# A change to a kernel

A Trainium2 kernel in raw Bass. Each change is traced through the code before it is run; then its result is given, and at the end why.

## The inputs

From the reference program:

~~~python
kernel_name = 'mk_seq_postln_d1_jaxref_r8_d602ba'
_drawn_inputs = setup_inputs
def setup_inputs(seed: int=0):
    np.random.seed(seed)
    _w = jnp.asarray
    def _L0_attn_setup():
        import jax, jax.numpy as jnp
        import numpy as np
        DIM = 128
        N_HEADS = 16
        B, T = (2, 256)
        key = jax.random.key(seed)
        ks = jax.random.split(key, 9)
        s = 1.0 / np.sqrt(DIM)
        return {'x': jax.random.normal(ks[0], (B, T, DIM), dtype=jnp.float32), 'Wq': jax.random.normal(ks[1], (DIM, DIM), dtype=jnp.float32) * s, 'bq': jnp.zeros((DIM,), dtype=jnp.float32), 'Wk': jax.random.normal(ks[2], (DIM, DIM), dtype=jnp.float32) * s, 'bk': jnp.zeros((DIM,), dtype=jnp.float32), 'Wv': jax.random.normal(ks[3], (DIM, DIM), dtype=jnp.float32) * s, 'bv': jnp.zeros((DIM,), dtype=jnp.float32), 'Wo': jax.random.normal(ks[4], (DIM, DIM), dtype=jnp.float32) * s, 'bo': jnp.zeros((DIM,), dtype=jnp.float32)}
    _L0_attn_in = _L0_attn_setup()
    def _L0_ffn_setup():
        import jax, jax.numpy as jnp
        import numpy as np
        B, S, D, E, F = (2, 128, 128, 14, 256)
        key = jax.random.key(seed)
        k0, k1, k2, k3 = jax.random.split(key, 4)
        h = jax.random.normal(k0, (B, S, D), jnp.float32)
        gate_w = jax.random.normal(k1, (E, D), jnp.float32) * 0.02
        w1 = jax.random.normal(k2, (E, D, F), jnp.float32) * (1.0 / np.sqrt(D).astype(np.float32))
        b1 = jnp.zeros((E, F), jnp.float32)
        w2 = jax.random.normal(k3, (E, F, D), jnp.float32) * (1.0 / np.sqrt(F).astype(np.float32))
        b2 = jnp.zeros((E, D), jnp.float32)
        return {'h': h, 'gate_w': gate_w, 'w1': w1, 'b1': b1, 'w2': w2, 'b2': b2}
    _L0_ffn_in = _L0_ffn_setup()
    _d = {'L0_attn_x': _L0_attn_in['x'], 'L0_attn_Wq': _L0_attn_in['Wq'], 'L0_attn_bq': _L0_attn_in['bq'], 'L0_attn_Wk': _L0_attn_in['Wk'], 'L0_attn_bk': _L0_attn_in['bk'], 'L0_attn_Wv': _L0_attn_in['Wv'], 'L0_attn_bv': _L0_attn_in['bv'], 'L0_attn_Wo': _L0_attn_in['Wo'], 'L0_attn_bo': _L0_attn_in['bo'], 'L0_ffn_gate_w': _L0_ffn_in['gate_w'], 'L0_ffn_w1': _L0_ffn_in['w1'], 'L0_ffn_b1': _L0_ffn_in['b1'], 'L0_ffn_w2': _L0_ffn_in['w2'], 'L0_ffn_b2': _L0_ffn_in['b2']}
    _x0 = _d['L0_attn_x']
    _d['L0_attn_x'] = jax.random.normal(jax.random.fold_in(jax.random.key(seed), 1), (8, 512, 128), dtype=_x0.dtype)
    del _x0
    return _d
def setup_inputs(seed=0):
    import zlib
    import numpy as np
    out = dict(_drawn_inputs(seed))
    spreads = {'L0_attn_bq': (0.0, 0.63),
     'L0_attn_bk': (0.0, 0.8),
     'L0_attn_bv': (0.0, 0.1),
     'L0_attn_bo': (0.0, 0.1),
     'L0_ffn_b1': (0.0, 0.348),
     'L0_ffn_b2': (0.0, 0.1)}
    factors = {}
    for name, (base, spread) in spreads.items():
        noise = np.random.default_rng([zlib.crc32(name.encode()), seed]).standard_normal(out[name].shape)
        drawn = base * np.exp(spread * noise) if base else spread * noise
        out[name] = jnp.asarray(drawn.astype(out[name].dtype))
    for name, factor in factors.items():
        out[name] = (out[name] * factor).astype(out[name].dtype)
    return out
~~~

## The kernel

This version passes the check below. Parts that the changes do not touch are left out, as marked.

~~~python
from contextlib import ExitStack
import concourse.bass as bass
from concourse import mybir
ALU = mybir.AluOpType
ACT = mybir.ActivationFunctionType
AX = mybir.AxisListType
F32 = mybir.dt.float32
F32R = mybir.dt.float32r
BF16 = mybir.dt.bfloat16
I32 = mybir.dt.int32
U32 = mybir.dt.uint32
def post_ln_attention_moe(nc, x, xT, WqT, bq, WkT, bk, WvT, bv, WoT, bo, gateT, w1, b1T, w2, b2, out):
    B, T, D = x.shape
    P = 128
    H = 16
    HD = D // H
    NQ = T // P
    NG = H // 4
    E, _, F = w1.shape
    FC = F // P
    NTOK = B * T
    TILES = NTOK // P
    TOPK = 2
    REG = NTOK + P
    ROW = D + 4
# ... lines 26 to 28 left out
    RING = 4
# ... lines 30 to 37 left out
    FULL = 32
# ... lines 39 to 44 left out
    NBANK = 10
    NUNIT = 5
    EB = NQ * E
    with ExitStack() as ctx:
# ... lines 49 to 63 left out
        DG = D + E
# ... lines 65 to 73 left out
        PER = NQ * TOPK * D
        side = sb("side", [P, 3 * PER])
        part = {n: side[:, T // 2 * at:T // 2 * (at + 1)].bitcast(BF16)
                for at, n in enumerate(("q_1", "q_2", "q_3", "k_1", "k_2", "k_3"))}
# ... lines 78 to 82 left out
        vst = sb("vst", [P, NQ, H, 48])
        nmax = sb("nmax", [P, NG, 16])
        nmrows = sb("nmrows", [P, 2, 32], BF16)
        probs = sb("probs", [P, 2, 2, 5 * T])
# ... lines 87 to 89 left out
        o_sb = sb("o_sb", [P, TB, 32])
# ... lines 91 to 100 left out
        x1s = [[sb(f"x1_{parity}_{choice}", [P, NQ, ROW]) for choice in ("first", "second")]
               for parity in ("even", "odd")]
        xr = sb("xr", [P, TILES * D])
# ... lines 104 to 110 left out
        rank = sb("rank", [P, NQ, E])
# ... lines 112 to 149 left out
        def fin_o(q):
            home = vst[:].rearrange("p i h w -> p (i h w)") if q < 3 else \
                side[:] if q < KNOWN else experts[:].rearrange("p e f -> p (e f)")
            at = (q % 3) * PER
# ... lines 154 to 164 left out
        psum = ctx.enter_context(nc.psum_tensor("psum", [P, 8, T], F32))
        ps_s = psum[:, 0:4, :].rearrange("p (s k) t -> p s k t", s=2)
        ps_t = psum[:, 4:6, :]
        ps_o = psum[:, 6, :]
        ps_m = psum[:, 7, :]
        S = {n: sem(n) for n in """
# ... lines 171 to 178 left out
            stats_ready aggr_ready vpe_ready rstd_ready moff_link moff_ready x1_ready x1_ids x1b_ready xr_copied
# ... lines 180 to 185 left out
        ITEMS = ("ot", "q", "k", "va", "vb", "on", "woa", "wob", "rk")
        filled = {n: sem(n + "_filled") for n in ITEMS if n not in ("ot", "on")}
        drained = {n: sem(n + "_drained") for n in ITEMS if n not in ("q", "k")}
        xs_loaded = [sem(f"xs_loaded_{r}") for r in range(STEP)]
        scattered = [sem(f"scattered_{parity}") for parity in ("even", "odd")]
        y_scattered = [sem(f"y_scattered_{r}") for r in range(STEP)]
# ... lines 192 to 234 stand in the diff
            return LINKS_POOL * min(b, KNOWN) + 2 * max(b - KNOWN, 0)
        def closing(b):
            return b == B - 1
        def last_group(b, c):
            return closing(b) and c == NG - 1
        def ahead(b, c, n):
            return b + (c + n) // NG, (c + n) % NG
        def owner(b, c, item):
# ... lines 243 to 262 stand in the diff
                body(b, b % 2)
        def multiply(eng, c):
            first = HD * (c - 1)
            eng.tensor_tensor(o_sb[:, :, first:first + 2 * HD].rearrange("p n (two d) -> p n two d", two=2),
                              ov[:].rearrange("p n (two w) -> p n two w", two=2)[:, :, :, 0:HD],
                              rz[:].unsqueeze(3).to_broadcast([P, TB, 2, HD]), ALU.mult).then_inc(S["o_ready"], 1)
        def lookup(engine, row, top, j):
            at = j if j < FULL else j - FULL
            _, found = nc.values_load_multi_w_load_instructions(
                tile_ei[j >= FULL][row:row + 1, at:at + LOOK], engines=(engine,), min_val=0, max_val=top,
# ... lines 273 to 283 left out
        def late(engine, j, n):
            first = j - lags(engine, j)[n]
# ... lines 286 to 306 left out
        def tile_live(j, count=NT):
            return 0 <= j < count
        def seg(g, j):
            h = g % 2
            at = {0: h * T, 1: 2 * T + h * T, 3: 2 * T + h * T + 3 * P, 2: 4 * T + h * 2 * P}[j]
            return at, T - P * j
        def pad_rows(eng, engine, first, end):
            eng.wait_ge(S["free_known"], 1)
            _, rows = nc.values_load_multi_w_load_instructions(
# ... lines 316 to 321 left out
        def _(sp):
# ... lines 323 to 350 left out
            def load_stacks(b, c, odd):
                if b == 0 and c == 0:
                    return
                if not (b == 0):
                    sp.wait_ge(S["st_filled"], (b - 1) * NBANK * NG + (c + 1) * NBANK)
# ... lines 356 to 363 left out
            def send_maxima(b, c):
                _, oc, n = owner(b, c, "m")
                sp.wait_ge(S["m_turned"], n + 1)
                if live(b):
                    sp.wait_ge(S["st_filled"], (b * NG + c) * NBANK + 1)
# ... lines 369 to 371 left out
            def store_part(b, name, n, odd):
# ... lines 373 to 378 left out
                first = 4 * HD if b == 0 else 0
                sp.dma_start(rows[first:P], part[f"{name}_{n}"][first:P, :].unsqueeze(1).to_broadcast(
                    [P - first, rows.shape[1], T])).then_inc(S[name + "_stored"], 16)
            def store_parts(b, name, odd):
                if name == "q" or not (b == 1):
                    for cc in range(NG):
                        taken = b if name == "q" else b - 1
                        if cc == 0:
                            taken = taken - 1
                        if not (taken == 0):
# ... lines 389 to 394 stand in the diff
                        found = lookup(mybir.EngineType.SP, 1, DUMP, j)
                    if j >= STEP:
                        sp.wait_ge(y_scattered[j % STEP], 16 * (j // STEP))
                    sp.dma_start(xs[:, j % STEP, :], xs_dram[bass.ds(found[(j - first) % LOOK], P), :]
                                 ).then_inc(xs_loaded[j % STEP], 16)
            def body(b, odd):
                for c in range(NG):
                    nb, ncg = ahead(b, c, 3)
                    if live(nb):
# ... lines 404 to 406 left out
                    if live(owner(b, c, "m")[0]):
# ... lines 408 to 423 left out
                    if c == 3 and live(b + 2):
                        store_parts(b + 2, "k", odd)
                    if c == 1 and live(b) and live(b + 1):
                        sp.wait_ge(filled["vb"], b + 1)
                        sp.dma_start(xTv_sb[:], xT[bass.ds(b + 1, 1)].rearrange("b d t -> (b d) t")
                                     ).then_inc(S["xTv_loaded"], 16)
                    if c == 2 and live(b):
                        if not (b == 0):
                            sp.wait_ge(S["xbo_ready"], b)
                        sp.dma_start(xb[:, :, 0:D], x[bass.ds(b, 1)].rearrange("b (i p) d -> p (b i) d", p=P)
                                     ).then_inc(S["x_loaded"], 16)
                    if c == 0 and b == B:
                        sp.wait_ge(S["tables_ready"], 1)
# ... lines 437 to 446 stand in the diff
            batches(body)
            load_tiles(STEP, STEP + OUT_FIRST)
# ... lines 449 to 467 left out
            sp.wait_ge(S["pv_filled"], NG * B)
# ... lines 469 to 486 left out
        def _(pool):
# ... lines 488 to 545 left out
            def positions(b, odd):
                pool.wait_ge(drained["rk"], b + 1)
                link, n = S["place_link"], placed_by(b)
                pool.tensor_tensor(placed[:], hot[:], rank[:].unsqueeze(1).to_broadcast([P, TOPK, NQ, E]), ALU.mult
                                   ).then_inc(link, 1)
                pool.wait_ge(link, n + 1)
                pool.tensor_tensor(placed[:, :, :, 0:7], placed[:, :, :, 0:7], placed[:, :, :, 7:E], ALU.add
                                   ).then_inc(link, 1)
                pool.wait_ge(link, n + 2)
                pool.tensor_tensor(placed[:, :, :, 0:3], placed[:, :, :, 0:3], placed[:, :, :, 3:6], ALU.add
                                   ).then_inc(link, 1)
                pool.wait_ge(link, n + 3)
                pool.tensor_tensor(placed[:, :, :, 0:1], placed[:, :, :, 0:1], placed[:, :, :, 1:2], ALU.add
                                   ).then_inc(link, 1)
                pool.tensor_tensor(placed[:, :, :, 2:3], placed[:, :, :, 2:3], placed[:, :, :, 6:7], ALU.add
                                   ).then_inc(link, 1)
                pool.wait_ge(link, n + 5)
                pool.tensor_tensor(posf[:].unsqueeze(3), placed[:, :, :, 0:1], placed[:, :, :, 2:3], ALU.add
                                   ).then_inc(link, 1)
                pool.wait_ge(link, n + LINKS_POOL)
                if not (b < 2):
                    pool.wait_ge(scattered[odd], (b - odd) * (NQ * TOPK * 8))
# ... lines 568 to 584 stand in the diff
                                    (4, pr[:, 2 * T:4 * T].rearrange("p (n t) -> p n t", t=T)[:, :, 3 * P:4 * P]),
                                    (5, pr[:, 4 * T:5 * T].rearrange("p (n t) -> p n t", t=2 * P)[:, :, 0:P])):
                                pool.wait_ge(S["exp_done"], n + 5 * p + upto)
                                pool.affine_select(out=view, in_=view, compare_op=ALU.is_ge, fill=0.0, base=0,
                                                   pattern=[[0, view.shape[1]], [1, P]], channel_multiplier=-1
                                                   ).then_inc(S["masked"], 1)
                            send_rows(b, c, p, odd)
                            if closing(b) and (c, p) == (2, 0):
                                place_ids(b - 1, 1 - odd)
                            if closing(b) and (c, p) in LAST["early"]:
                                send(b - 1, 1 - odd, LAST["early"][c, p])
                            if c == 0 and p == 0 and live(b - 1):
# ... lines 597 to 608 left out
            def scale_output(b, c):
                pairs = (b * NG + c) // 2
                pool.wait_ge(S["rz_ready"], pairs + 1)
                if c == 1 and b > 0:
                    pool.wait_ge(drained["on"], b)
                multiply(pool, c)
            def add_bias(b):
                pool.wait_ge(S["x_loaded"], 16 * (b + 1))
                if not (b == 0):
                    pool.wait_ge(drained["wob"], b)
                else:
                    pool.wait_ge(S["bo_folded"], 1)
                pool.wait_ge(drained["vb"], b + 1)
                pool.tensor_tensor(xbo[:], xb[:], bo_bc[:].unsqueeze(1).to_broadcast([P, NQ, DG]),
                                   ALU.add).then_inc(S["xbo_ready"], 1)
            def place_ids(b, odd):
# ... lines 625 to 628 left out
                for k in range(TOPK):
                    pool.tensor_copy(x1s[odd][k][:, :, D:D + 1].bitcast(I32), slot[:, k, :].unsqueeze(2)
                                     ).then_inc(S["x1_ids"], 1)
                pool.wait_ge(S["x1_ids"], TOPK * (b + 1))
                pool.tensor_scalar(slot[:], slot[:], float(T * TOPK), None, ALU.add).then_inc(S["slot_ready"], 1)
            def send_rows(b, c, p, odd):
# ... lines 635 to 642 stand in the diff
                    pool.wait_ge(S["x1_ids"], TOPK * (b + 1))
                    pool.wait_ge(S["x1b_ready"], b + 1)
                for n in these:
                    k, i = n // NQ, n % NQ
                    pool.indirect_dma_start(
                        xs_dram, bass.IndirectOffsetOnAxis(pos[:, odd, k, i:i + 1], 0), x1s[odd][k][:, i, :], None,
                        bounds_check=DUMP - 1).then_inc(scattered[odd], 16)
            def put_out(first, end):
                for j in range(first, end):
                    u = j % STEP
                    pool.wait_ge(S["y_copied"], j + 1)
                    pool.indirect_dma_start(
                        o_dram, bass.IndirectOffsetOnAxis(xs[:, u, D:D + 1].bitcast(I32), 0), y_sb[:, u, :], None,
# ... lines 656 to 658 left out
            def spread(n):
                these = SPREADS[n]
                at, count = these[0], len(these)
# ... lines 662 to 673 left out
        def _(act):
            def exp_bank(b, c, k):
                n = (b * NG + c) * NBANK + k
                act.wait_ge(S["st_filled"], n + 1)
                if k == 0 and not (b * NG + c < 2):
                    act.wait_ge(S["pv_first"], b * NG + c - 1)
                if k == 2 and not (b * NG + c < 2):
                    act.wait_ge(S["pv_filled"], b * NG + c - 1)
                p, kk = k // 5, k % 5
                act.activation(probs[:, c % 2, p, kk * T:(kk + 1) * T], ps_t[:, k % 2, :], ACT.Exp,
                               scale=SCALE).then_inc(S["exp_done"], 1)
# ... lines 685 to 695 left out
            def keep_values(b, item):
                first = 0 if item == "va" else 2
                halves = ps_m[:, 0:2 * DG].rearrange("p (i w) -> p i w", i=2)
                act.wait_ge(filled[item], b + 1)
# ... lines 700 to 703 left out
                if item == "va" and not (b == 0):
                    act.wait_ge(S["xbo_ready"], b)
                act.activation(xb[:, first:first + 2, D:DG], halves[:, :, D:DG], ACT.Copy
                               ).then_inc(drained[item], 1)
            def layernorm_rows(b, rows, odd):
                if not (b < 2):
                    act.wait_ge(scattered[odd], (b - odd) * (NQ * TOPK * 8))
                    act.wait_ge(S["xr_copied"], 16 * (b - 1))
                act.wait_ge(S["moff_ready"], b + 1)
                for i in rows:
                    act.activation(x1s[odd][0][:, i, 0:D], y[:, i, 0:D], ACT.Identity, bias=moff[:, i:i + 1],
                                   scale=rstd_of(b)[:, i:i + 1]).then_inc(S["x1_ready"], 1)
# ... lines 716 to 736 stand in the diff
                        if b == B and (c, k) == (0, 0):
                            act.wait_ge(S["iota_ready"], 7)
                            act.activation(hT_sb[:, 1, 0:1], tile_no[:], ACT.Gelu)
                        if b == B:
                            for j in TAIL["act"].get((c, k), ()):
# ... lines 742 to 757 left out
            def step(j):
# ... lines 759 to 764 left out
                if tile_live(j):
# ... lines 766 to 768 left out
                    for ch in range(FC):
                        last = act.activation(hT_sb[:, j % RING, P * ch:P * ch + P], psum[:, 2 + j % 2, P * ch:P * ch + P],
                                              ACT.Gelu, bias=expert(j)[:, B1_AT + ch:B1_AT + ch + 1])
                    last.then_inc(S["gelu_done"], 1)
# ... lines 773 to 787 left out
            def scale_rows(q, rows):
                for n in rows:
                    at = xr[:, q * T + P * n:q * T + P * n + P]
# ... lines 791 to 801 left out
        def _(pe):
            def columns(out, stationary, moving, **flags):
                for g in range(4):
                    last = pe.matmul(out[32 * g:32 * g + 32], stationary[:, 32 * g:32 * g + 32], moving,
                                     skip_group_check=True, **flags)
# ... lines 807 to 811 left out
            def score_unit(b, c, u):
# ... lines 813 to 823 left out
                for x in range(2):
                    bank = ps_s[:, (c + u) % 2, x, :]
                    for t, at in UNIT_PARTS[u]:
                        first, w = TWO * t + STRIP * x, TWO * t + STRIP * (x + 1)
# ... lines 828 to 831 left out
                    masked = TWO - STRIP * x
                    t, at = UNIT_PARTS[u][-1]
                    end = at + TWO * (t + 1)
# ... lines 835 to 840 left out
                    for g in range(4):
                        last = pe.matmul(diag_blocks[32 * g:32 * g + 32], bident[:, 0:STRIP],
                                         bmask[:, 0:len(UNIT_PARTS[u]), 0:masked], start=False, stop=True,
                                         skip_group_check=True)
                    last.then_inc(S["s_filled"], 1)
            def score_bank(b, c, k):
                n = (b * NG + c) * NBANK + k
                if k == 0:
                    pe.wait_ge(S["m_rows"], 32 * (b * NG + c + 1))
                if not (n < 2):
                    pe.wait_ge(S["exp_done"], n - 1)
                pair, kk = k // 5, k % 5
                for g in (2 * pair, 2 * pair + 1):
                    for j in range(NQ):
                        at, w = seg(g, j)
                        if at // T == kk:
                            last = columns(ps_t[:, k % 2, at % T:at % T + w],
                                           kst[:, c, g % 2, pair, P * j:P * j + P],
                                           qst[:, c, pair, P * j:T], start=True, stop=True)
                            if last_group(b, c):
# ... lines 861 to 886 stand in the diff
                    pe.wait_ge(S["wq_loaded" if name == "q" else "wk_loaded"], 16)
                pe.wait_ge(S["xT_loaded"], 16 * (b + 1))
                whole_or_columns(b, bank, (wq_sb if name == "q" else wk_sb)[:], xT_sb[:], True
                                 ).then_inc(filled[name], 1)
            def take_off(b, name, n, bank):
# ... lines 892 to 894 left out
                whole_or_columns(b, bank, nident[:], part[f"{name}_{n}"][:], False
                                 ).then_inc(S[name + "_left"], 1)
            def shared(b, c, k, item, odd):
                ob, oc, n = owner(b, c, item)
# ... lines 899 to 904 stand in the diff
                    pe.wait_ge(drained[prev[0]], prev[1])
                if item in ("q", "k"):
                    if item == "k" and b == 0:
                        pe.wait_ge(S["bo_folded"], 1)
                    project(ob, item, ps_m)
                    return
                halves = ps_m[:, 0:2 * DG].rearrange("p (i w) -> p i w", i=2)
                if item in ("va", "vb"):
                    if ob == 0 and item == "va":
                        pe.wait_ge(S["weights_loaded"], 16)
                    pe.wait_ge(S["xTv_loaded"], 16 * (ob + 1))
                    for n in range(2):
                        i = n if item == "va" else n + 2
                        last = columns(halves[:, n, :], xTv_sb[:, P * i:P * i + P], wv_sb[:], start=True, stop=True)
                if item in ("woa", "wob"):
                    if closing(ob) and item == "woa":
                        pe.wait_ge(S["tables_ready"], 1)
                    pe.wait_ge(drained["on"], ob + 1)
                    for n in range(2):
                        i = n if item == "woa" else n + 2
                        last = columns(halves[:, n, :], onT_sb[:, P * i:P * i + P], wo_sb[:], start=True, stop=True)
                if item == "rk":
                    if ob == 0:
                        pe.wait_ge(S["const_ready"], 4)
                    pe.wait_ge(S["hot_ready"], ob + 1)
                    columns(ps_m[:, 0:EB], tri[:], hotb[:].rearrange("p i e -> p (i e)"), start=True, stop=False)
                    for i in range(NQ):
                        behind = NQ - i
                        last = columns(ps_m[:, E * (i + 1):EB + E].rearrange("p (n e) -> p n e", e=E), ones[:],
                                       hotb[:, i:i + 1, :].to_broadcast([P, behind, E]), start=False,
                                       stop=(i == NQ - 1))
                last.then_inc(filled[item], 1)
            def body(b, odd):
                for c in range(NG):
                    sb_, sc_ = ahead(b, c, 2)
                    pb_, pc_ = ahead(b, c, -1)
                    if b == -1 and c == 2:
                        pe.wait_ge(S["st_zeroed"], 2)
                        pe.wait_ge(S["idents_ready"], 2)
# ... lines 944 to 950 stand in the diff
                        if live(b):
                            score_bank(b, c, k)
                        pv_at = PV_LAST if b == B else PV_AT
                        if k in pv_at and live(pb_):
                            pv(pb_, pc_, pv_at[k])
                        if (b, c) == (0, 2) and k in FOLD_AT:
                            fold(FOLD_AT[k])
                        if b == B:
                            for j in TAIL["pe"].get((c, k), ()):
# ... lines 960 to 970 stand in the diff
            def turn_table(n):
                if n == 0:
                    pe.wait_ge(drained["rk"], B - 1)
                    pe.wait_ge(S["first_link"], FIRST_STEPS)
                else:
                    pe.wait_ge(drained["rk"], B)
# ... lines 977 to 982 left out
            def fold(part):
                if part == 0:
                    pe.wait_ge(drained["vb"], 1)
# ... lines 986 to 988 left out
                if part == 1:
                    pe.wait_ge(S["w_turned_out"], 1)
                    pe.wait_ge(S["gate_centred"], 1)
                    for n in range(2):
                        last = pe.matmul(ps_m[:, E * n:E * n + E], turned_w[:, n, :], wv_sb[:, D:DG],
                                         start=True, stop=True)
                    last.then_inc(S["gate_folded"], 1)
# ... lines 996 to 1000 left out
            def step(j):
                first, second = late("pe", j, 0), late("pe", j, 1)
                if tile_live(j):
# ... lines 1004 to 1007 left out
                    else:
                        pe.wait_ge(S["s_reduced"], NUNIT * NG * B)
                        pe.wait_ge(S["experts_loaded"], 16 * 5)
                    pe.transpose(psum[:, j % 2, 0:P], xs[:, r, 0:D], ident[:]).then_inc(S["xsT_filled"], 1)
                if tile_live(first):
                    pe.wait_ge(S["xsT_copied"], first + 1)
                    pe.wait_ge(S["w_copied"], first + 1)
                    if first >= 2:
                        pe.wait_ge(S["gelu_done"], first - 1)
                    for ch in range(FC):
                        last = pe.matmul(psum[:, 2 + first % 2, P * ch:P * ch + P], expert(first)[:, P * ch:P * ch + P],
                                         xsT[:, first % RING, :], start=True, stop=True)
                    last.then_inc(S["h_filled"], 1)
                if tile_live(second):
# ... lines 1022 to 1032 left out
                    for ch in range(FC):
                        last = pe.matmul(y_bank(second), hT_sb[:, second % RING, P * ch:P * ch + P],
# ... lines 1035 to 1037 left out
            def warm_up():
                pe.wait_ge(S["scratch_src"], 4)
                for _ in range(5):
                    pe.matmul(ps_o, filler[:, 0, 0:P], filler[:, 0, 0:T], start=True, stop=True,
                              skip_group_check=True)
# ... lines 1043 to 1062 left out
            for n in (1, 2, 3):
                last = pick("q", n, 1, ps_t[:, 0, :])
# ... lines 1065 to 1095 left out
        def _(dve):
# ... lines 1097 to 1152 left out
            def reduce_unit(b, c, u):
# ... lines 1154 to 1156 left out
                for t, at in UNIT_PARTS[u]:
                    last = dve.tensor_reduce(nmax[:, c, 2 * t:2 * t + 2], ps[:, :, at:at + TWO * (t + 1)], AX.X,
                                             ALU.max, negate=True)
                last.then_inc(S["s_reduced"], 1)
            def normalise(b, c, by_dve):
                pairs = (b * NG + c) // 2
                dve.wait_ge(S["pv_filled"], b * NG + c + 1)
                if not (pairs < 1):
                    dve.wait_ge(S["o_ready"], pairs)
                dve.transpose(ov[:].rearrange("p n w -> p (n w)"), ps_o).then_inc(drained["ot"], 1)
                dve.wait_ge(drained["ot"], pairs + 1)
                halves = ov[:].rearrange("p n (two w) -> p n two w", two=2)
                dve.reciprocal(rz[:].unsqueeze(3), halves[:, :, :, HD:HD + 1]).then_inc(S["rz_ready"], 1)
                if by_dve:
                    dve.wait_ge(S["rz_ready"], pairs + 1)
                    multiply(dve, c)
            def turn_rows(b):
                if not (b == 0):
                    dve.wait_ge(filled["wob"], b)
                dve.wait_ge(S["o_ready"], NG // 2 * (b + 1))
                dve.transpose(onT_sb[:], o_sb[:].rearrange("p n w -> p (n w)")).then_inc(drained["on"], 1)
# ... lines 1178 to 1201 left out
            def last_bias():
                dve.wait_ge(S["x_loaded"], 16 * B)
                dve.wait_ge(drained["wob"], B - 1)
                dve.wait_ge(drained["vb"], B)
                dve.tensor_tensor(xbo[:], xb[:], bo_bc[:].unsqueeze(1).to_broadcast([P, NQ, DG]),
                                  ALU.add).then_inc(S["xbo_ready"], 1)
            def statistics(b, rows):
                dve.wait_ge(drained["woa" if rows[0] == 0 else "wob"], b + 1)
                for i in rows:
                    dve.bn_stats(st[:, i, :], y[:, i, 0:D]).then_inc(S["stats_ready"], 1)
# ... lines 1212 to 1214 left out
                    dve.bn_aggr(mv[:, i, :], st[:, i, :]).then_inc(S["aggr_ready"], 1)
            def shared(b, c, item, odd):
# ... lines 1217 to 1222 stand in the diff
                    halves = ps_m[:, 0:2 * DG].rearrange("p (i w) -> p i w", i=2)
                    dve.wait_ge(filled[item], ob + 1)
                    if item == "woa":
                        dve.wait_ge(S["xbo_ready"], ob + 1)
                        if not (ob == 0):
                            dve.wait_ge(S["lg_link"], ob)
                    dve.tensor_tensor(y[:, first:first + 2, :], halves, xbo[:, first:first + 2, :], ALU.add
                                      ).then_inc(done, 1)
                if item == "rk":
                    dve.wait_ge(filled["rk"], ob + 1)
                    dve.wait_ge(S["top_link"], NTOP * (ob + 1))
                    dve.tensor_tensor(rank[:], ps_m[:, 0:EB].rearrange("p (i e) -> p i e", i=NQ),
                                      nxt[:].unsqueeze(1).to_broadcast([P, NQ, E]), ALU.add
                                      ).then_inc(S["rank_link"], 1)
                    dve.wait_ge(S["rank_link"], ob + 1)
                    dve.tensor_tensor(nxt[:], nxt[:], ps_m[:, EB:EB + E], ALU.add).then_inc(done, 1)
            def logits(b):
                dve.wait_ge(drained["wob"], b + 1)
# ... lines 1241 to 1246 left out
            def top_part(b, part):
                link = S["top_link"]
                if part == 0:
                    dve.wait_ge(drained["woa"], b + 1)
                    dve.wait_ge(drained["wob"], b + 1)
                    for i in range(NQ):
                        dve.max(best[:, b * NQ + i, :], y[:, i, D:DG]).then_inc(link, 1)
                if part == 1:
                    for i in range(NQ):
                        top_wait(b, i + 1)
                        dve.max_index(best_at[:, i, :], best[:, b * NQ + i, :], y[:, i, D:DG]).then_inc(link, 1)
                if part == 2:
                    top_wait(b, 2 * NQ)
                    if not (b == 0):
                        dve.wait_ge(S["place_link"], placed_by(b - 1) + 1)
                    dve.tensor_tensor(hot[:], column[:].unsqueeze(1).to_broadcast([P, TOPK, NQ, E]),
                                      best_at[:, :, 0:TOPK].rearrange("p i k -> p k i").unsqueeze(3).to_broadcast(
                                          [P, TOPK, NQ, E]), ALU.is_equal).then_inc(link, 1)
                if part == 3:
                    top_wait(b, NTOP)
                    dve.tensor_tensor(hotb[:], hot[:, 0], hot[:, 1], ALU.add).then_inc(S["hot_ready"], 1)
                if part == 4 and b == B - 1:
                    dve.wait_ge(S["lg_link"], B)
                    dve.tensor_tensor(top_v[:], best[:, :, 0:TOPK], rstd[:].unsqueeze(2).to_broadcast([P, TILES, TOPK]),
                                      ALU.mult).then_inc(link, 1)
                    top_wait(b, NTOP + 1)
                    every = lgm[:].rearrange("p (t e) -> p t e", e=E)
                    dve.tensor_tensor(every, every, top_v[:, :, 0:1].to_broadcast([P, TILES, E]),
                                      ALU.subtract).then_inc(link, 1)
                    dve.tensor_tensor(dm[:], top_v[:, :, 1], top_v[:, :, 0], ALU.subtract).then_inc(link, 1)
            def counts():
                return dve.tensor_tensor(tabs[:, 0, :], nxt[:], reg0[:], ALU.subtract)
            def tiles(table, last_part):
# ... lines 1280 to 1347 left out
            def step(j):
# ... lines 1349 to 1352 left out
                if tile_live(y_of) and (j < TAIL_STEPS["dve"] or y_of >= TAIL_STEPS["dve"] - ADD_LAG):
                    if y_of == 0:
                        dve.wait_ge(S["pv_filled"], NG * B - 1)
# ... lines 1356 to 1358 left out
                if tile_live(j):
# ... lines 1360 to 1363 left out
                    if j == WR // 2:
                        dve.wait_ge(S["st_filled"], NBANK * NG * B)
# ... lines 1366 to 1380 left out
            def rank_part(b, part, odd):
                link, n = S["place_link"], placed_by(b)
                if part == 0:
                    dve.wait_ge(S["pos_ready"], b)
                    dve.wait_ge(drained["rk"], b + 1)
# ... lines 1386 to 1395 left out
            def body(b, odd):
                for c in range(NG):
# ... lines 1398 to 1400 left out
                    sb_, sc_ = ahead(b, c, 2)
                    for k in range(NBANK):
                        if k in UNIT_AT and live(sb_):
                            reduce_unit(sb_, sc_, UNIT_AT[k])
                            if UNIT_AT[k] == NUNIT - 1:
# ... lines 1406 to 1425 stand in the diff
                        if (c, k) == IDS_AT and b == B:
# ... lines 1427 to 1435 stand in the diff
                            for j in TAIL["dve"].get((c, k), ()):
# ... lines 1437 to 1443 stand in the diff
                            first_table(1)
                        if closing(b) and (c, k) == TABLE_AT[3]:
# ... lines 1446 to 1457 left out
            dve.wait_ge(S["xr_copied"], 16 * B)
            for q in range(B + 1):
# ... lines 1460 to 1464 left out
                if g >= 0:
# ... lines 1466 to 1468 left out
                    for n in range(NQ):
                        dve.bn_stats(fin_st[:, g % 2, n, :], xr[:, g * T + P * n:g * T + P * n + P]).then_inc(S["fin_moments"], 1)
# ... lines 1471 to 1519 left out
~~~

## The check

Each version is built for the chip and then run in the instruction-level simulator with its race detector on. The run must end, and the outputs must be finite and agree with the reference within bounds. A version can fail by a data race, a semaphore race, a deadlock, NaN or inf, wrong values, a read of memory that it has not written, or a refusal by the build. The simulator fills memory that was never written with NaN and refuses most reads of bytes that still belong to an earlier tile.

## Change 1, to the kernel above

~~~diff
--- before.py
+++ after.py
@@ -192,43 +192,52 @@
         o_loaded = [sem(f"o_loaded_{q}") for q in range(B)]
         out_stored = sem("out_stored")
         qk_loaded = [sem(f"qk_loaded_{c}") for c in range(NG)]
-        MISC = {
-            (0, 2): "q", (0, 9): "va",
-            (1, 1): "vb", (1, 3): "woa", (1, 5): "wob",
-            (2, 4): "rk", (3, 2): "k"}
-        PART_STEP = 2
+        PART_STEP = 3
         UNIT_AT = {1: 0, 3: 1, 5: 2, 7: 3, 9: 4}
         STRIP = 32
         TWO = 2 * STRIP
         UNIT_PARTS = ([(7, 0)], [(6, 0), (0, 7 * TWO)], [(5, 0), (1, 6 * TWO)], [(4, 0), (2, 5 * TWO)], [(3, 0)])
-        PV_AT = {4: (0,), 8: (1, 3, 2)}
-        PV_LAST = {6: (0,), 9: (1, 3, 2)}
+        PIECES = {"0a": (0, 0, T // 2), "0b": (0, T // 2, T), "1": (1, P, T), "3": (3, 3 * P, T), "2": (2, 2 * P, T)}
+        PV_AT = {3: ("0a",), 5: ("0b",), 7: ("1",), 9: ("3", "2")}
+        PV_LAST = {6: ("0a", "0b"), 9: ("1", "3", "2")}
         PV_MASKS = {0: 4, 1: 4, 3: 5, 2: 6}
         PV_EXPS = {0: 7, 1: 9, 3: 9, 2: 10}
-        OT_AT = (0, 8, -1)
-        ON_AT = (1, 1)
+        OT_AT = (1, 0, -2)
         OT_LAST = (1, 0, -2)
         FOLD_AT = {0: 0, 3: 1, 6: 2}
-        SHARED_AT = {(1, 4): "woa", (1, 6): "wob", (2, 5): "rk"}
-        STATS_AT = {(1, 5): (0, 1), (1, 7): (2, 3)}
-        AGGR_AT = (1, 8)
+        STEADY = {
+            "misc": {(0, 1): "q", (0, 9): "va", (1, 1): "vb", (1, 3): "rk_late", (1, 6): "woa", (1, 8): "wob", (2, 1): "k"},
+            "on": (1, 4),
+            "shared": {(1, 3): "rk_late", (1, 6): "woa", (1, 8): "wob"},
+            "stats": {(1, 7): (0, 1), (1, 9): (2, 3)}, "aggr": (2, 0),
+            "top": {(2, 6): (0,), (3, 4): (1,)}, "top_late": {(0, 2): (2,), (0, 6): (3,)},
+            "ln": {(3, 0): (0,), (3, 2): (1,), (3, 4): (2,), (3, 6): (3,)}, "copy": (3, 8), "rank": None}
+        OPENING = dict(STEADY, misc={(0, 1): "q", (0, 9): "va", (1, 1): "vb", (3, 1): "k"})
+        CLOSING = {
+            "misc": {(0, 9): "va", (1, 1): "vb", (1, 3): "rk_late", (1, 6): "woa", (1, 8): "wob", (2, 9): "rk"},
+            "on": (1, 3),
+            "shared": {(1, 4): "rk_late", (1, 7): "woa", (1, 9): "wob", (3, 0): "rk"},
+            "stats": {(1, 8): (0, 1), (2, 0): (2, 3)}, "aggr": (2, 1),
+            "top": {(2, 1): (0,), (2, 3): (1,), (2, 4): (2,), (2, 5): (3,)}, "top_late": {(0, 2): (2,), (0, 6): (3,)},
+            "ln": {(2, 6): (0, 1), (2, 8): (2, 3)}, "copy": (3, 0), "rank": (3, 0)}
+        ENDING = {
+            "misc": {(1, 3): "woa", (1, 5): "wob", (2, 4): "rk"},
+            "on": None,
+            "shared": {(1, 4): "woa", (1, 6): "wob", (2, 5): "rk"},
+            "stats": {(1, 5): (0, 1), (1, 7): (2, 3)}, "aggr": (1, 8),
+            "top": {(1, 8): (0,), (2, 0): (1,), (2, 1): (2,), (2, 2): (3,), (3, 4): (4,)}, "top_late": {},
+            "ln": {(2, 6): (0, 1), (2, 8): (2, 3)}, "copy": (3, 1), "rank": (2, 6)}
         LOGITS_AT = (2, 2)
-        RANK_AT = (2, 6)
-        LN_AT = {(2, 6): (0, 1), (2, 8): (2, 3)}
-        TOP_AT = {(1, 8): (0,), (2, 0): (1,), (2, 1): (2,), (2, 2): (3,), (3, 4): (4,)}
         NTOP = 2 * NQ + 1
         LINKS_POOL = 6
         LAST = {
-            "ln": {(2, 4): (0, 1), (2, 6): (2, 3)},
-            "copy": (2, 8),
-            "scatter": {(0, 0): (2,), (0, 1): (3, 4), (1, 0): (5, 6), (1, 1): (7,)},
+            "scatter": {(1, 1): (0, 1), (2, 0): (2, 3, 4, 5), (2, 1): (6, 7)},
             "early": {(2, 1): range(TOPK * NQ)}}
         TABLE_AT = ((2, 0), (3, 0), (3, 7), (3, 8))
         BIAS_AT = (0, 3)
         IDS_AT = (0, 4)
         OFFSET_AT = (2, 1)
-        SCATTER_NEXT = {(3, 1): (0, 1)}
-        SCATTER_AT = {(0, 0): (2,), (0, 1): (3,), (1, 0): (4,), (1, 1): (5,), (2, 0): (6,), (2, 1): (7,)}
+        SCATTER_AT = {(1, 1): (0,), (2, 0): (1, 2), (2, 1): (3,), (3, 0): (4, 5), (3, 1): (6, 7)}
         def live(b):
             return 0 <= b < B
         def placed_by(b):
@@ -243,20 +252,17 @@
             if item == "m":
                 bb, cc = ahead(b, c, 1)
                 return bb, cc, bb * NG + cc
-            bb = b + {"q": 1, "k": 2, "va": 0, "vb": 0}.get(item, -1)
+            bb = b + {"q": 1, "k": 2, "va": 0, "vb": 0, "rk_late": -2}.get(item, -1)
             return bb, None, bb
-        ORDER = sorted(MISC)
+        def plan(b):
+            return OPENING if b < 1 else ENDING if b == B else CLOSING if closing(b) else STEADY
+        PRODUCTS = [(bb, at, plan(bb)["misc"][at]) for bb in range(-1, B + 1) for at in sorted(plan(bb)["misc"])]
         def before(b, c, k):
-            n = ORDER.index((c, k))
-            bb = b
-            for _ in range(3 * len(ORDER)):
-                n -= 1
-                if n < 0:
-                    n, bb = len(ORDER) - 1, bb - 1
-                item = MISC[ORDER[n]]
-                ob, _, count = owner(bb, ORDER[n][0], item)
+            n = PRODUCTS.index((b, (c, k), plan(b)["misc"][c, k]))
+            for bb, at, item in reversed(PRODUCTS[:n]):
+                ob, _, count = owner(bb, at[0], item)
                 if live(ob):
-                    return item, count + 1
+                    return item.removesuffix("_late"), count + 1
             return None
         def batches(body):
             for b in range(-1, B + 1):
@@ -389,6 +395,10 @@
                             sp.wait_ge(qk_loaded[cc], taken * 48)
                 for n in (1, 2, 3):
                     store_part(b, name, n, odd)
+            def keep_rows(b, odd):
+                sp.wait_ge(S["x1_ready"], (b + 1) * NQ)
+                sp.dma_start(xr[:, bass.ds(b * T, T)].rearrange("p (i d) -> p i d", i=NQ), x1s[odd][0][:, :, 0:D]
+                             ).then_inc(S["xr_copied"], 16)
             def load_tiles(first, end):
                 for j in range(first, end):
                     if (j - first) % LOOK == 0:
@@ -437,10 +447,10 @@
                         for parity in range(2):
                             sp.wait_ge(scattered[parity], KNOWN // 2 * NQ * TOPK * 16)
                         load_tiles(0, STEP)
-                    if c == 2 and live(b - 1):
-                        sp.wait_ge(S["x1_ready"], b * NQ)
-                        sp.dma_start(xr[:, bass.ds((b - 1) * T, T)].rearrange("p (i d) -> p i d", i=NQ),
-                                     x1s[1 - odd][0][:, :, 0:D]).then_inc(S["xr_copied"], 16)
+                    if c == 0 and live(b - 2):
+                        keep_rows(b - 2, odd)
+                    if c == 2 and b == B:
+                        keep_rows(b - 1, 1 - odd)
             for n in (1, 2, 3):
                 store_part(0, "k", n, 0)
                 store_part(0, "q", n, 0)
@@ -568,17 +578,17 @@
                 pool.tensor_copy(pos[:, odd, :, :], posf[:]).then_inc(S["pos_ready"], 1)
             def body(b, odd):
                 for c in range(NG):
-                    if c == 3 and live(b) and live(b - 1) and not closing(b):
-                        positions(b - 1, 1 - odd)
                     if live(b):
                         n = (b * NG + c) * NBANK
                         for p in range(2):
-                            if p == 1 and c == 0 and live(b - 1):
+                            if p == 0 and c == 1 and live(b - 1):
                                 scale_output(b - 1, 3)
-                            if p == 1 and c == 2 and not closing(b):
+                            if p == 0 and c == 3 and not closing(b):
                                 scale_output(b, 1)
-                            if c == 1 and p == 1 and live(b - 1):
+                            if c == 2 and p == (0 if closing(b) else 1) and live(b - 1):
                                 reciprocal_spread(b - 1)
+                            if c == 1 and p == 1 and live(b - 2) and b < B:
+                                positions(b - 2, odd)
                             pr = probs[:, c % 2, p, :]
                             for upto, view in () if last_group(b, c) else (
                                     (4, pr[:, 0:4 * T].rearrange("p (n t) -> p n t", t=T)[:, :, 0:P]),
@@ -635,8 +645,6 @@
                 at = LAST["scatter"] if closing(b) else SCATTER_AT
                 if (c, p) in at and live(b - 2):
                     send(b - 2, odd, at[c, p])
-                if (c, p) in SCATTER_NEXT and live(b - 1) and not closing(b):
-                    send(b - 1, 1 - odd, SCATTER_NEXT[c, p])
             def send(b, odd, these):
                 if 0 in these:
                     pool.wait_ge(S["pos_ready"], b + 1)
@@ -716,21 +724,22 @@
             def body(b, odd):
                 for c in range(NG):
                     for k in range(NBANK):
-                        item = MISC.get((c, k - 1) if k else (c - 1, NBANK - 1))
+                        misc = plan(b)["misc"]
+                        item = misc.get((c, k - 1) if k else (c - 1, NBANK - 1))
                         if item in ("va", "vb") and live(owner(b, c, item)[0]):
                             keep_values(owner(b, c, item)[0], item)
                         for name in ("q", "k"):
                             for n in (1, 2, 3):
-                                if MISC.get((c, k - 1 - PART_STEP * (n - 1))) == name:
+                                if misc.get((c, k - 1 - PART_STEP * (n - 1))) == name:
                                     ob = owner(b, c, name)[0]
                                     if live(ob) and not (ob == 0):
                                         take_part(ob, name, n, ps_m)
                         if live(b):
                             exp_bank(b, c, k)
-                        ln_at = LAST["ln"] if closing(b) else LN_AT
+                        ln_at = plan(b)["ln"]
                         if (c, k) in ln_at and live(b - 1):
                             layernorm_rows(b - 1, ln_at[c, k], 1 - odd)
-                        if (c, k) == (LAST["copy"] if closing(b) else (3, 1)) and live(b - 1):
+                        if (c, k) == plan(b)["copy"] and live(b - 1):
                             act.wait_ge(S["x1_ready"], NQ * b)
                             act.activation(x1s[1 - odd][1][:, :, 0:D], x1s[1 - odd][0][:, :, 0:D], ACT.Copy
                                            ).then_inc(S["x1b_ready"], 1)
@@ -861,26 +870,28 @@
                                 last = columns(ps_t[:, k % 2, at % T:at % T + P], bmask[:, 0, :], bident[:],
                                                start=False, stop=True)
                 last.then_inc(S["st_filled"], 1)
-            def pv(b, c, tiles):
+            def pv(b, c, pieces):
                 n = b * NG + c
                 if last_group(b, c):
-                    pe.wait_ge(S["exp_done"], NBANK * n + max(PV_EXPS[j] for j in tiles))
+                    pe.wait_ge(S["exp_done"], NBANK * n + max(PV_EXPS[PIECES[piece][0]] for piece in pieces))
                 else:
-                    pe.wait_ge(S["masked"], 6 * n + max(PV_MASKS[j] for j in tiles))
-                if 0 in tiles:
+                    pe.wait_ge(S["masked"], 6 * n + max(PV_MASKS[PIECES[piece][0]] for piece in pieces))
+                if "0a" in pieces:
                     pe.wait_ge(drained["vb"], b + 1)
                     if c % 2 == 0 and n >= 2:
                         pe.wait_ge(drained["ot"], n // 2)
-                for j in tiles:
+                for piece in pieces:
+                    j, first, end = PIECES[piece]
                     for g in range(4):
-                        at, w = seg(g, j)
+                        at = seg(g, j)[0] - P * j
                         own = 16 - 16 * (c % 2)
-                        last = pe.matmul(ps_o[32 * g:32 * g + 32, P * j:T], vst[:, j, 4 * c + g, own:own + 32],
-                                         probs[:, c % 2, g // 2, at:at + w], start=(j == 0 and c % 2 == 0),
-                                         stop=(j == 2 and c % 2 == 1), skip_group_check=True)
-                    if j == 0:
+                        last = pe.matmul(ps_o[32 * g:32 * g + 32, first:end], vst[:, j, 4 * c + g, own:own + 32],
+                                         probs[:, c % 2, g // 2, at + first:at + end],
+                                         start=(piece == "0a" and c % 2 == 0), stop=(piece == "2" and c % 2 == 1),
+                                         skip_group_check=True)
+                    if piece == "0b":
                         last.then_inc(S["pv_first"], 1)
-                if 2 in tiles:
+                if "2" in pieces:
                     last.then_inc(S["pv_filled"], 1)
             def project(b, name, bank):
                 if b == 0:
@@ -899,6 +910,7 @@
                 if not live(ob) or (item in ("q", "k") and ob == 0):
                     return
                 prev = before(b, c, k)
+                item = item.removesuffix("_late")
                 if prev is not None and prev[0] in ("q", "k"):
                     pe.wait_ge(S[prev[0] + "_parts"], 3 * prev[1])
                 elif prev is not None:
@@ -944,7 +956,7 @@
                         pe.wait_ge(S["masks_ready"], 8)
                     waiting = (b, c) == (-1, 3)
                     if waiting:
-                        shared(b, c, 2, "k", odd)
+                        shared(b, c, 1, "k", odd)
                     for k in range(NBANK):
                         if k in UNIT_AT and live(sb_):
                             score_unit(sb_, sc_, UNIT_AT[k])
@@ -960,11 +972,12 @@
                                 step(j)
                         if closing(b) and (c, k) == TABLE_AT[2]:
                             turn_table(0)
-                        if (c, k) in MISC and not (waiting and MISC[c, k] == "k"):
-                            shared(b, c, k, MISC[c, k], odd)
+                        misc = plan(b)["misc"]
+                        if (c, k) in misc and not (waiting and misc[c, k] == "k"):
+                            shared(b, c, k, misc[c, k], odd)
                         for name in ("q", "k"):
                             for n in (1, 2):
-                                if MISC.get((c, k - PART_STEP * n)) == name:
+                                if misc.get((c, k - PART_STEP * n)) == name:
                                     ob = owner(b, c, name)[0]
                                     if live(ob) and not (ob == 0):
                                         take_off(ob, name, n, ps_m)
@@ -1217,6 +1230,7 @@
                 ob, oc, n = owner(b, c, item)
                 if not live(ob):
                     return
+                item = item.removesuffix("_late")
                 done = drained[item]
                 if item in ("woa", "wob"):
                     first = 0 if item == "woa" else 2
@@ -1406,20 +1420,20 @@
                                 split_maxima(sb_, sc_)
                         parity, ot_at, back = OT_LAST if b == B else OT_AT
                         if k == ot_at and live(ahead(b, c, back)[0]) and c % 2 == parity:
-                            normalise(*ahead(b, c, back), b == B or closing(b) and c > 0)
+                            normalise(*ahead(b, c, back), b == B or closing(b) and c == NG - 1)
                             if b == B:
                                 turn_rows(b - 1)
-                        if (c, k) == ON_AT and live(b) and live(b - 1):
+                        if (c, k) == plan(b)["on"] and live(b - 1):
                             turn_rows(b - 1)
                         if (b, c) == (0, 2) and k - 1 in FOLD_AT:
                             fold(FOLD_AT[k - 1])
-                        if (c, k) in SHARED_AT:
-                            shared(b, c, SHARED_AT[c, k], odd)
-                        if (c, k) in STATS_AT and live(b - 1):
-                            statistics(b - 1, STATS_AT[c, k])
-                        if (c, k) == AGGR_AT and live(b - 1):
+                        if (c, k) in plan(b)["shared"]:
+                            shared(b, c, plan(b)["shared"][c, k], odd)
+                        if (c, k) in plan(b)["stats"] and live(b - 1):
+                            statistics(b - 1, plan(b)["stats"][c, k])
+                        if (c, k) == plan(b)["aggr"] and live(b - 1):
                             aggregates(b - 1)
-                        if (c, k) == AGGR_AT and b == B:
+                        if (c, k) == plan(b)["aggr"] and b == B:
                             last_variance()
                         if (c, k) == OFFSET_AT and b == B:
                             last_offset()
@@ -1427,9 +1441,12 @@
                             last_ids()
                         if (c, k) == LOGITS_AT and b == B:
                             logits(b - 1)
-                        if (c, k) in TOP_AT and live(b - 1):
-                            for part in TOP_AT[c, k]:
+                        if (c, k) in plan(b)["top"] and live(b - 1):
+                            for part in plan(b)["top"][c, k]:
                                 top_part(b - 1, part)
+                        if (c, k) in plan(b)["top_late"] and live(b - 2):
+                            for part in plan(b)["top_late"][c, k]:
+                                top_part(b - 2, part)
                         if b == B and (c, k) == BIAS_AT:
                             last_bias()
                         if b == B:
@@ -1437,7 +1454,7 @@
                                 step(j)
                         if closing(b) and (c, k) == TABLE_AT[0]:
                             first_table(0)
-                        if (c, k) == RANK_AT and live(b - 1) and b >= B - 1:
+                        if (c, k) == plan(b)["rank"] and live(b - 1):
                             for n in range(3):
                                 rank_part(b - 1, n, 1 - odd)
                         if closing(b) and (c, k) == TABLE_AT[1]:
~~~

### Trace

1. Hunks in order.
 - Constants: `MISC` becomes per-batch plans. `PART_STEP` is 3. PV is cut into five pieces, and OT moves to (odd c, k=0, back 2). Scatter tables move.
 - `owner`/`before`: adds `rk_late` (batch b-2), and the predecessor is found in `PRODUCTS`.
 - SP: `keep_rows` copies x1s to xr, at loop b c=0 for b-2, and at b=B c=2 for 7.
 - Pool: moves `scale_output`, `reciprocal_spread`, `positions`, and drops `SCATTER_NEXT`.
 - ACT: `plan` tables for values, parts, layernorm and copy.
 - PE: `pv` pieces on bank 6, and products on bank 7.
 - DVE: `plan` tables, `top_late`, by_dve only at c=3 of closing.

2. Does every item run exactly once? rk_late runs in loops 2..7 for batches 0..5, `rk` in loop 7 for 6, and `rk` in loop 8 for 7. Top parts 0,1 of batch b run in loop b+1 and parts 2,3 in loop b+2 for b=0..5. Batch 6 has all four in loop 7; batch 7 has five in loop 8. `top_link` still grows by 9 per batch in order (batch 7's part 4 adds 3 more afterwards), so `NTOP * (ob + 1)` holds.

3. Bank 7 predecessors.
 - Loop -1: k at (3,1) finds q of batch 0 and waits `q_parts` 3. `shared(b, c, 1, "k", odd)` uses k=1, which is in `PRODUCTS`, so `index` succeeds.
 - Loop 0: q waits `k_parts` 6 and va waits `q_parts` 6.
 - Loop 2: rk_late follows vb; woa waits `drained["rk"]` 1 because `before` strips the suffix.
 - Loop 7: rk at (2,9) follows wob of batch 6.
 - Loop 8: woa waits `drained["rk"]` 7.
 The rk drain comes with the second reader of bank 7 (`nxt`), after `rank` was waited for. No product enters while the bank is read.

4. Parts with step 3: q is projected at k=1. ACT takes parts at k=2,5,8, and PE takes off at 4,7. va at 9 waits for all three. k at (2,1) has the same spacing.

5. PV pieces. `at = seg(g, j)[0] - P * j`: for j=2 and h=1, 4T+256-256+256 gives 4T+256 to 4T+512, the old range. j=0 is 0..255 and 256..511. Does 0b need its own start? The Trainium skill (PSUM) states that `first_mm` clears the whole bank over the written quadrant, and a matmul without it overwrites where the bit is clear. 0a with start=True clears quadrant g's 512 columns, and 0b then overwrites. In odd c both add. Order among matmuls on PE is program order. `pv_first` rises after 0b for all four g, so both probs banks of j=0 are free.

6. vst: va of batch b overwrites values used by pv(b-1,3), whose "3","2" are now at k=9. In PE's k=9 iteration `pv` precedes `shared`, so `filled["va"]` follows those reads; `keep_values` waits for it.

7. Output pairs: loop b c=1 normalises (b-1,3), and c=3 normalises (b,1). Pool scales at (1,p0) and (3,p0), each after DVE's `rz_ready`. Loop 7 c=3 is by DVE, where Pool is excluded by `not closing(b)`. Loop 7 c=1 is by Pool. Loop 8 c=1 is by DVE with (7,3). One multiply per pair. The next 0a at (odd c, k=3) waits `drained["ot"]`, met at DVE k=0, which needs only PE's previous k=9: no cycle.

8. turn_rows(b-1) at (1,4) needs `o_ready` 2b, given by Pool at (1,p0), before Pool's `positions`. woa at PE (1,6) needs `drained["on"]`. `positions(b-2)` at Pool (1,p1) needs rk from DVE (1,3), which needs PE (1,3), whose pv waits, of Pool's work, only for masks of c=0. This closes.

9. `hot` and `rank`: part 2 of batch b (loop b+2) waits `placed_by(b - 1) + 1`. positions(b-1) ran at loop b+1 (1,p1), and its first link reads both buffers. Loop 7: part 2 of 6 at DVE (2,4) waits positions(5) at Pool (1,p1), which needs rk_late(5) at DVE (1,4), earlier. `hotb` is rewritten only after DVE has waited for the previous rk's fill.

10. Could Pool's early send in loop 7 at (2,p1) lock? It needs `pos_ready` 7 from rank_part at DVE (3,0) and `x1b_ready` 7 from ACT (3,0). DVE (3,0) needs pv(7,1) at PE (2,9), with masks of c=1 already issued, and rk's fill, which needs `hot_ready` from DVE (2,5). ACT (3,0) needs PE (3,0) and layernorm at (2,6),(2,8). That needs Pool's spread at (2,p0), before Pool's masks there; it needs DVE aggregates at (2,1). None needs Pool beyond (2,p1), and group (7,3) has no masks. No cycle.

11. Scatter coverage: 0; 1,2; 3; 4,5; 6,7 for b-2, and in closing 0,1; 2..5; 6,7. All eight go once. layernorm(b-1) waits for batch b-3's full count, sent wholly in loop b-1. Batch 6's early increments cannot fill batch 4's count, since layernorm(6) waited for 384.

12. xr copies: parity for b-2 is `odd`, for 7 at b=B it is `1 - odd`; both match. Copies 0..5 go in loops 2..7, 6 and 7 in loop 8. layernorm(b') needs copy b'-2, issued in loop b'. Copy b'-1 is issued at the start of loop b'+1, perhaps before that wait. The skill's DMA page warns that two DMAs in flight on one semaphore can fill a count. The copies are a loop apart, and the older one is issued far earlier than before relative to nothing else. No printed wait on SP is on `xr_copied` itself; the former placement likewise let copy b'-1 start before layernorm(b'). Only a small doubt remains.

13. y reuse: woa(b) at DVE (1,6) writes y while layernorm(b-1) ended at ACT (3,6) of loop b. ACT's later `drained["vb"]` goes to PE, then to `filled`, then to DVE; this closes it. moff is rewritten by Pool after exp_done waits of the next batch, later in ACT's FIFO.

14. Tables: `nxt` holds batches 0..5 at (2,0) of loop 7, since rk_late(5) is at (1,4). At (3,0) `shared` and rank_part (with its wait on drained rk) precede `first_table(1)`. turn_table(0) at (3,7) waits 7, met.

15. Left out: Pool's `place_ids`, add_bias and logits placement, and part-taking waits. No printed line sets them against the new order.

16. Weighing: no certain fault appears. The riskiest new access is 0b on bank 6 without start, closed by `start=(piece == "0a" and c % 2 == 0)` clearing the whole bank. The xr count and unseen Pool placements leave the remaining doubt. The forecast is a pass.

Verdict before the run: it passes the check (chance of passing: 77 in 100).

### Result

The version passed the check. It also gave the right result on a Trainium2 chip.

## Why change 1 passed

A near version failed with a data race:

~~~text
RaceCondition: Single-core race (core 0)
WRITE(o_sb) without proper synchronization with prior op WRITE(o_sb) which is DVE instruction #505, but this WRITE is only synchronized with DVE instructions through #504.
Prior Instruction I-13866 : DVE TensorTensor wait:S[rz_ready]>=14 out=[dt.float32@o_sb_set+16:[[512, 128], [32, 16], [1, 16]]] in=[dt.float32@ov_set:[[512, 128], [16, 32], [1, 8]], dt.float32@rz_set:[[32, 128], [1, 32], [0, 8]]] op=AluOpType.mult  update:S[o_ready]++1
[cut]
~~~

From that version to this one:

~~~diff
--- before.py
+++ after.py
@@ -1421,5 +1421,5 @@
                         parity, ot_at, back = OT_LAST if b == B else OT_AT
                         if k == ot_at and live(ahead(b, c, back)[0]) and c % 2 == parity:
-                            normalise(*ahead(b, c, back), b == B or closing(b) and c > 0)
+                            normalise(*ahead(b, c, back), b == B or closing(b) and c == NG - 1)
                             if b == B:
                                 turn_rows(b - 1)
~~~

In the closing loop b=7, the new `OT_AT = (1, 0, -2)` normalises pair (6,3) at c=1 and pair (7,1) at c=3. Pool now runs `scale_output(b - 1, 3)` under `p == 0 and c == 1 and live(b - 1)`, closing loop included. It skips `scale_output(b, 1)` there through `not closing(b)`. DVE must therefore multiply only at c=3, which `closing(b) and c == NG - 1` states.

The near version's `closing(b) and c > 0` is also true at c=1. DVE then multiplies pair (6,3) as well as Pool. The message fits. For (6,3), `pairs` is 27 // 2 = 13, so the wait is `rz_ready` >= 14, and `first = HD * (c - 1)` is 8 * 2 = 16, the `o_sb_set+16` shown. The second writer is not named in the kept text. It is likely Pool's multiply, whose `rz_ready` wait covers DVE's reciprocal but not the DVE multiply after it, matching "only synchronized with DVE instructions through #504". Both would also raise `o_ready`. The rule comes from the code (one multiplier per pair) and from the message (two writes need an ordering).

The trace in hindsight. The forecast was right. Step 7 decided it: it assigned loop 7 c=1 to Pool and c=3 to DVE, one multiply per pair, which is what the near version breaks.
Step 12, "issued far earlier than before", is false: for n up to 6, batch n's copy moved from loop n+1, c=2, to loop n+2, c=0, so later; batch 7's stayed at loop 8, c=2.
Step 7's "needs only PE's previous k=9" is incomplete: `normalise` also waits on `o_ready` for the previous pair. In the loops up to b=7 that comes from Pool's multiply two groups earlier, and in loop 8 from DVE's own, so the finding of no cycle stands.
Step 13, "ACT's later `drained["vb"]`", fails for woa(7): `ENDING` has no vb. There pv(7,3)'s `exp_done` wait of 320 puts layernorm(6) first, through PE's `filled`.
Step 13's moff claim and step 15 rest on left-out lines. The pass settles the xr count and Pool placement doubts for the simulator; the chip run shows only a right result.

To carry over. When a change moves the slot of work that two engines share by condition, list for each batch, the closing one included, which engine's condition is true, and check that exactly one engine writes and increments.
